# Layer-1 residual operand taken from the resident X tile by SBUF-to-SBUF DMAs instead of a separate fp32 DRAM input

A Trainium2 kernel in raw Bass for eight cores, reviewed for correctness before it was run.

## The reference

~~~python
import numpy as np
import jax
import jax.numpy as jnp
def _softmax(x, axis=-1):
    return jax.nn.softmax(x, axis=axis)
def _gelu(x):
    return jax.nn.gelu(x, approximate=True)
def _silu(x):
    return jax.nn.silu(x)
def _sigmoid(x):
    return jax.nn.sigmoid(x)
def _layernorm(x, axis=-1, eps=1e-5):
    m = jnp.mean(x, axis=axis, keepdims=True)
    v = jnp.var(x, axis=axis, keepdims=True)
    return (x - m) / jnp.sqrt(v + eps)
def _scatter_add(tgt, idx, src, axis=0):
    return tgt.at[idx].add(src)
def _segment_sum(src, seg, n):
    return jax.ops.segment_sum(src, seg, n)
kernel_name = 'mk_seq_postln_d1_jaxref_4096_a33fb0'
def setup_inputs(seed: int = 0):
    np.random.seed(seed)
    _w = jnp.asarray
    def _L0_attn_setup():
        import jax, jax.numpy as jnp
        import numpy as np
        BH = 32
        BW = 32
        key = jax.random.key(seed)
        k1, k2, k3, k4 = jax.random.split(key, 4)
        B, S, K, N = (2, 2048, 4096, 4096)
        data = jax.random.normal(k1, (B, S, K), dtype=jnp.float32)
        weight = jax.random.normal(k2, (N, K), dtype=jnp.float32) * 0.02
        bias = jax.random.normal(k3, (N,), dtype=jnp.float32) * 0.02
        Nb, Kb = (N // BH, K // BW)
        block_on = jax.random.uniform(k4, (Nb, Kb)) < 0.3
        mask = jnp.repeat(jnp.repeat(block_on, BH, axis=0), BW, axis=1).astype(jnp.int32)
        return {'data': data, 'mask': mask, 'weight': weight, 'bias': bias}
    _L0_attn_in = _L0_attn_setup()
    def _L0_ffn_setup():
        import jax, jax.numpy as jnp
        import numpy as np
        E = 8
        R = 16
        TOP_K = 2
        SCALING = 32.0 / 16.0
        D_IN = 4096
        D_OUT = 4096
        key = jax.random.key(seed)
        ks = jax.random.split(key, 6)
        x = jax.random.normal(ks[0], (4, 2048, D_IN), jnp.float32)
        Wb = jax.random.normal(ks[1], (D_OUT, D_IN), jnp.float32) * 0.02
        bias = jax.random.normal(ks[2], (D_OUT,), jnp.float32) * 0.02
        Wr = jax.random.normal(ks[3], (E, D_IN), jnp.float32) * 0.01
        A = jax.random.normal(ks[4], (E, R, D_IN), jnp.float32) * (1.0 / np.sqrt(D_IN))
        Bm = jax.random.normal(ks[5], (E, D_OUT, R), jnp.float32) * 0.01
        return {'x': x, 'Wb': Wb, 'bias': bias, 'Wr': Wr, 'A': A, 'Bm': Bm}
    _L0_ffn_in = _L0_ffn_setup()
    _d = {
        "L0_attn_data": _L0_attn_in["data"],
        "L0_attn_mask": _L0_attn_in["mask"],
        "L0_attn_weight": _L0_attn_in["weight"],
        "L0_attn_bias": _L0_attn_in["bias"],
        "L0_ffn_Wb": _L0_ffn_in["Wb"],
        "L0_ffn_bias": _L0_ffn_in["bias"],
        "L0_ffn_Wr": _L0_ffn_in["Wr"],
        "L0_ffn_A": _L0_ffn_in["A"],
        "L0_ffn_Bm": _L0_ffn_in["Bm"],
    }
    _x0 = _d["L0_attn_data"]
    _d["L0_attn_data"] = jax.random.normal(jax.random.fold_in(jax.random.key(seed), 1), (4, 4096, 4096), dtype=_x0.dtype)
    del _x0
    return _d
def reference(L0_attn_data, L0_attn_mask, L0_attn_weight, L0_attn_bias, L0_ffn_Wb, L0_ffn_bias, L0_ffn_Wr, L0_ffn_A, L0_ffn_Bm):
    def _L0_attn_ref(data, mask, weight, bias):
        import jax, jax.numpy as jnp
        import numpy as np
        BH = 32
        BW = 32
        N, K = weight.shape
        Nb, Kb = (N // BH, K // BW)
        bm = mask.reshape(Nb, BH, Kb, BW).sum(axis=(1, 3)) > 0
        wb = weight.reshape(Nb, BH, Kb, BW) * bm[:, None, :, None].astype(weight.dtype)
        w = wb.reshape(N, K)
        out = jnp.einsum('bsk,nk->bsn', data, w) + bias
        return out
    def _L0_ffn_ref(x, Wb, bias, Wr, A, Bm):
        import jax, jax.numpy as jnp
        import numpy as np
        E = 8
        R = 16
        TOP_K = 2
        SCALING = 32.0 / 16.0
        D_IN = 4096
        D_OUT = 4096
        xf = x.reshape(-1, x.shape[-1])
        T = xf.shape[0]
        logits = xf @ Wr.T
        probs = jax.nn.softmax(logits, axis=-1)
        topk_p, topk_i = jax.lax.top_k(probs, TOP_K)
        topk_p = topk_p / jnp.sum(topk_p, axis=-1, keepdims=True)
        w = jnp.zeros((T, E), xf.dtype).at[jnp.arange(T)[:, None], topk_i].add(topk_p)
        h = jnp.einsum('ti,eri->ter', xf, A)
        lora = jnp.einsum('ter,te,eor->to', h, w, Bm) * SCALING
        base = xf @ Wb.T + bias
        out = (base + lora).reshape(*x.shape[:-1], D_OUT)
        return out
    x = L0_attn_data
    x = _layernorm(x + _L0_attn_ref(x, L0_attn_mask, L0_attn_weight, L0_attn_bias), axis=-1)
    x = _layernorm(x + _L0_ffn_ref(x, L0_ffn_Wb, L0_ffn_bias, L0_ffn_Wr, L0_ffn_A, L0_ffn_Bm), axis=-1)
    return x
~~~

## The kernel before

This version passed the check below.

~~~python
import contextlib
import numpy as np
import ml_dtypes
import concourse.bass as bass
import concourse.mybir as mybir
from concourse.bass_utils import run_bass_kernel_spmd
F32 = mybir.dt.float32
BF16 = mybir.dt.bfloat16
I32 = mybir.dt.int32
AX = mybir.AxisListType.X
ALU = mybir.AluOpType
AF = mybir.ActivationFunctionType
BF = ml_dtypes.bfloat16
D = 4096
KT = D // 128
T = 2048
TW = 512
NTC = T // TW
E = 8
R = 16
ER = E * R
EPS = 1e-5
NCORES = 8
NW = 4
WT = KT + 1
NB = 4
NST = 4
NXR = 4
NSQ = 2
NO = 4
GRP = 4
def make_units():
    u = [(0, n, tc) for tc in range(4) for n in range(GRP)]
    u += [(0, n, tc) for n in range(GRP, KT - GRP) for tc in range(4)]
    u += [(0, n, tc) for tc in range(4) for n in range(KT - GRP, KT)]
    u += [(1, n, tc) for tc in (0, 1) for n in range(GRP)]
    u += [(1, n, tc) for n in range(GRP, KT) for tc in (0, 1)]
    u += [(2, n, tc) for n in range(KT - GRP) for tc in (2, 3)]
    u += [(2, n, tc) for tc in (2, 3) for n in range(KT - GRP, KT)]
    return u
UNITS = make_units()
NO_OF = {u: i + 1 for i, u in enumerate(UNITS)}
L1_UNITS = 128
L2A_END = 192
NUNITS = len(UNITS)
def tile_no(ph, n):
    return ph * KT + n
LAST_OF_TILE = {}
for _i, (_ph, _n, _tc) in enumerate(UNITS):
    LAST_OF_TILE[tile_no(_ph, _n)] = _i + 1
def build_program():
    nc = bass.Bass("TRN2", target_bir_lowering=False,
                   dynamic_dma_scratch_size=8192)
    def dram_in(name, shape, dt=F32):
        return nc.dram_tensor(name, shape, dt, kind="ExternalInput").ap()
    xk = dram_in("xk", [NTC, 8, 128, 4 * TW])
    xr = dram_in("xr", [KT, NTC, 128, TW])
    mask = dram_in("mask", [KT, 128, 4096], I32)
    w0 = dram_in("w0", [KT, 128, KT * 128])
    wb = dram_in("wb", [KT, 128, WT * 128])
    ba = dram_in("ba", [128, KT])
    bf_ = dram_in("bf", [128, KT])
    wr = dram_in("wr", [128, KT * E])
    am = dram_in("am", [128, KT * ER])
    out = nc.dram_tensor("out", [NTC, KT, 128, TW], F32,
                         kind="ExternalOutput").ap()
    rdr = nc.dram_tensor("rdr", [NTC, KT, 128, TW], BF16, kind="Internal").ap()
    udr = nc.dram_tensor("udr", [2, KT, 128, TW], BF16, kind="Internal").ap()
    identc = nc.inline_tensor(np.eye(128, dtype=BF), name="identc").ap()
    onesc = nc.inline_tensor(np.ones((128, 128), dtype=np.float32),
                             name="onesc").ap()
    selm = np.zeros((128, E), dtype=np.float32)
    for j in range(4):
        selm[32 * j:32 * j + E] = np.eye(E, dtype=np.float32)
    selc = nc.inline_tensor(selm, name="selc").ap()
    with contextlib.ExitStack() as st:
        sem = lambda name: st.enter_context(nc.semaphore(name))
        sbuf = lambda name, shape, dt: st.enter_context(
            nc.sbuf_tensor(name, shape, dt))
        psum = lambda name: st.enter_context(
            nc.psum_tensor(name, [128, 512], F32))
        X = sbuf("X", [128, NTC * KT * TW], BF16)
        wt = [sbuf(f"wt{i}", [128, WT * 128], BF16) for i in range(NW)]
        ovA = sbuf("ovA", [128, 4096], BF16)
        ovB = sbuf("ovB", [128, 4096], BF16)
        mstg = [ovA[:, i * 2048:(i + 1) * 2048] for i in range(2)]
        at = ovA[:, :]
        ostg = [ovA[:, i * 1024:(i + 1) * 1024].bitcast(F32) for i in range(NO)]
        xres = [ovB[:, i * 1024:(i + 1) * 1024].bitcast(F32)
                for i in range(NXR)]
        g_t = ovB[:, 0:2048]
        wx = ovB[:, 2048:2560]
        wnx = ovB[:, 2560:3072]
        stg = [sbuf(f"stg{i}", [128, TW], BF16) for i in range(NST)]
        S1 = sbuf("S1", [128, T], F32)
        S2 = sbuf("S2", [128, T], F32)
        sq = [sbuf(f"sq{i}", [128, TW], F32) for i in range(NSQ)]
        tmp = sbuf("tmp", [128, 2 * TW], F32)
        rstd = sbuf("rstd", [128, TW], F32)
        nmr = sbuf("nmr", [128, TW], F32)
        lgT = sbuf("lgT", [128, TW], F32)
        ident = sbuf("ident", [128, 128], BF16)
        onesf = sbuf("onesf", [128, 128], F32)
        sel = sbuf("sel", [128, E], F32)
        bat = sbuf("bat", [128, KT], F32)
        bft = sbuf("bft", [128, KT], F32)
        wrt = sbuf("wrt", [128, KT * E + 24], BF16)
        bs = sbuf("bs", [128, 4], F32)
        q = sbuf("q", [128, 4], F32)
        m1 = sbuf("m1", [128, 4], F32)
        dlt = sbuf("dlt", [128, 4 * E], F32)
        exr = sbuf("exr", [128, 4 * E], F32)
        lm = sbuf("lm", [128, 4 * E], F32)
        m2 = sbuf("m2", [128, 4], F32)
        msk = sbuf("msk", [128, 4 * E], F32)
        wv = sbuf("wv", [128, 4 * E], F32)
        smr = sbuf("smr", [128, 4], F32)
        rsr = sbuf("rsr", [128, 4], F32)
        wn = sbuf("wn", [128, 4 * E], BF16)
        pm = [psum(f"pm{i}") for i in range(NB)]
        ph_ = psum("ph")
        plog = psum("plog")
        pstA = psum("pstA")
        pstB = psum("pstB")
        def xt(tc, kt):
            o = (tc * KT + kt) * TW
            return X[:, o:o + TW]
        def xpiece(tc, p):
            o = (tc * KT + 4 * p) * TW
            return X[:, o:o + 4 * TW]
        s_x = [[sem(f"s_x{tc}_{p}") for p in range(8)] for tc in range(NTC)]
        s_r = [[sem(f"s_r{tc}_{p}") for p in range(8)] for tc in range(NTC)]
        s_w = [sem(f"s_w{i}") for i in range(NW)]
        s_mask = [sem(f"s_mask{i}") for i in range(2)]
        s_xres = [sem(f"s_xres{i}") for i in range(NXR)]
        s_spill = [sem(f"s_spill{i}") for i in range(NST)]
        s_urel = [sem(f"s_urel{i}") for i in range(NST)]
        s_out = [sem(f"s_out{i}") for i in range(NO)]
        s_at = sem("s_at")
        s_wr = sem("s_wr")
        s_const = [sem(f"s_const{i}") for i in range(5)]
        s_zero = sem("s_zero")
        s_mred = sem("s_mred")
        s_wm = sem("s_wm")
        s_unit = sem("s_unit")
        s_evict = sem("s_evict")
        s_s1 = sem("s_s1")
        s_sq = sem("s_sq")
        s_s2 = sem("s_s2")
        s_st = sem("s_st")
        s_var = sem("s_var")
        s_ln = sem("s_ln")
        s_rstd = sem("s_rstd")
        s_x1 = sem("s_x1")
        s_h = sem("s_h")
        s_lg = sem("s_lg")
        s_lgc = sem("s_lgc")
        s_tok = sem("s_tok")
        s_dlt = sem("s_dlt")
        s_exp = sem("s_exp")
        s_wn = sem("s_wn")
        s_wexp = sem("s_wexp")
        s_wx = sem("s_wx")
        s_g = sem("s_g")
        s_fin = sem("s_fin")
        s_v = sem("s_v")
        block = st.enter_context(nc.Block())
        @block.gpsimd
        def _(g):
            def load_mask(n):
                for h in range(2):
                    k = 2 * n + h
                    if k >= 2:
                        g.wait_ge(s_mred, k - 1)
                    g.dma_start(mstg[h], mask[n, :, h * 2048:(h + 1) * 2048]
                                ).then_inc(s_mask[h], 16)
            def load_w(ph, n):
                i = tile_no(ph, n)
                if i >= NW:
                    g.wait_ge(s_unit, LAST_OF_TILE[i - NW])
                if ph == 0:
                    g.dma_start(wt[i % NW][:, 0:KT * 128], w0[n, :, :]
                                ).then_inc(s_w[i % NW], 16)
                else:
                    g.dma_start(wt[i % NW][:, :], wb[n, :, :]
                                ).then_inc(s_w[i % NW], 16)
            def load_x(tc, p):
                g.dma_start(xpiece(tc, p), xk[tc, p, :, :]
                            ).then_inc(s_x[tc][p], 16)
            load_mask(0)
            load_w(0, 0)
            for p in range(8):
                load_x(0, p)
            load_mask(1)
            load_w(0, 1)
            for p in range(4):
                load_x(1, p)
            load_mask(2)
            load_w(0, 2)
            for p in range(4, 8):
                load_x(1, p)
            load_mask(3)
            load_w(0, 3)
            for tc in (2, 3):
                for p in range(8):
                    load_x(tc, p)
            for n in range(GRP, KT):
                load_mask(n)
                load_w(0, n)
            g.wait_ge(s_mred, 2 * KT)
            g.dma_start(at, am).then_inc(s_at, 16)
            g.wait_ge(s_zero, 1)
            g.dma_start(wrt[:, 0:KT * E], wr).then_inc(s_wr, 16)
            for ph in (1, 2):
                for n in range(KT):
                    load_w(ph, n)
        @block.sync
        def _(sy):
            sy.dma_start(bat[:, :], ba).then_inc(s_const[0], 16)
            sy.dma_start(bft[:, :], bf_).then_inc(s_const[1], 16)
            sy.dma_start(ident[:, :], identc).then_inc(s_const[2], 16)
            sy.dma_start(onesf[:, :], onesc).then_inc(s_const[3], 16)
            sy.dma_start(sel[:, :], selc).then_inc(s_const[4], 16)
            def reload(tc):
                sy.wait_ge(s_unit, NO_OF[(0, KT - 1, tc)])
                for p in range(8):
                    for kt in range(4 * p, 4 * p + 4):
                        i = NO_OF[(0, kt, tc)] - 1
                        sy.wait_ge(s_spill[i % NST], 16 * (i // NST + 1))
                    sy.dma_start(
                        xpiece(tc, p).rearrange("p (k t) -> p k t", t=TW),
                        rdr[tc, 4 * p:4 * p + 4, :, :].transpose([1, 0, 2])
                    ).then_inc(s_r[tc][p], 16)
            for i in range(L1_UNITS):
                _ph, n, tc = UNITS[i]
                if i >= NXR:
                    sy.wait_ge(s_evict, i - NXR + 1)
                sy.dma_start(xres[i % NXR], xr[n, tc, :, :]
                             ).then_inc(s_xres[i % NXR], 16)
                for c in range(3):
                    if i + 1 - NXR == NO_OF[(0, KT - 1, c)]:
                        reload(c)
            reload(3)
            for k in range(64 + 64):
                if k < 64:
                    i = NO_OF[(1, k % KT, k // KT)] - 1
                    sy.wait_ge(s_spill[i % NST], 16 * (i // NST + 1))
                    if k >= NST:
                        sy.wait_ge(s_fin, k - NST + 1)
                    else:
                        sy.wait_ge(s_spill[k % NST], 16 * (L2A_END // NST))
                        sy.wait_ge(s_s1, L2A_END)
                        sy.wait_ge(s_sq, L2A_END)
                    sy.dma_start(stg[k % NST][:, :], udr[k // KT, k % KT, :, :]
                                 ).then_inc(s_urel[k % NST], 16)
                if k >= NST:
                    j = k - NST
                    sy.wait_ge(s_fin, j + 1)
                    sy.dma_start(out[j // KT, j % KT, :, :], ostg[j % NO]
                                 ).then_inc(s_out[j % NO], 16)
            for j in range(124, 128):
                sy.wait_ge(s_fin, j + 1)
                sy.dma_start(out[j // KT, j % KT, :, :], ostg[j % NO]
                             ).then_inc(s_out[j % NO], 16)
            for s in s_out:
                sy.wait_ge(s, 16 * 128 // NO)
        @block.tensor
        def _(t):
            def stats(k, tc):
                t.wait_ge(s_s1, NO_OF[(0, KT - 1, tc)] if k < 4 else
                          NO_OF[(1 if tc < 2 else 2, KT - 1, tc)])
                t.wait_ge(s_s2, NO_OF[(0, KT - 1, tc)] if k < 4 else
                          NO_OF[(1 if tc < 2 else 2, KT - 1, tc)])
                if k == 0:
                    t.wait_ge(s_const[3], 16)
                else:
                    t.wait_ge(s_var, k)
                t.matmul(pstA[:, :], onesf[:, :], S1[:, tc * TW:(tc + 1) * TW],
                         start=True, stop=True)
                t.matmul(pstB[:, :], onesf[:, :], S2[:, tc * TW:(tc + 1) * TW],
                         start=True, stop=True).then_inc(s_st, 1)
            def low_rank(tc):
                if tc == 0:
                    t.wait_ge(s_at, 16)
                    t.wait_ge(s_wr, 16)
                else:
                    t.wait_ge(s_g, tc)
                for kt in range(KT):
                    if kt % 2 == 0:
                        t.wait_ge(s_x1, tc * 16 + kt // 2 + 1)
                    mm = t.matmul(ph_[:, :], at[:, kt * ER:(kt + 1) * ER],
                                  xt(tc, kt), start=(kt == 0),
                                  stop=(kt == KT - 1))
                mm.then_inc(s_h, 1)
                for kt in range(KT):
                    j = kt % 4
                    mm = t.matmul(plog[32 * j:32 * j + 32, :],
                                  wrt[:, kt * E:kt * E + 32], xt(tc, kt),
                                  start=(kt < 4), stop=(kt >= KT - 4))
                mm.then_inc(s_lg, 1)
            def by_token(tc):
                if tc == 0:
                    t.wait_ge(s_const[4], 16)
                t.wait_ge(s_lgc, tc + 1)
                for b in range(4):
                    mm = t.matmul(pstA[:, b * E:(b + 1) * E],
                                  lgT[:, b * 128:(b + 1) * 128], sel[:, :],
                                  start=True, stop=True)
                mm.then_inc(s_tok, 1)
            def expand(tc):
                if tc == 0:
                    t.wait_ge(s_const[2], 16)
                t.wait_ge(s_wn, tc + 1)
                for b in range(4):
                    mm = t.matmul(plog[:, b * 128:(b + 1) * 128],
                                  wnx[:, b * ER:(b + 1) * ER], ident[:, :],
                                  start=True, stop=True)
                mm.then_inc(s_wexp, 1)
            for i, (ph, n, tc) in enumerate(UNITS):
                slot = tile_no(ph, n) % NW
                w = wt[slot]
                first = ph > 0 and n == 0
                if ph == 1 and n == 0:
                    low_rank(tc)
                if (ph, n, tc) == (2, 0, 2):
                    low_rank(2)
                    t.wait_ge(s_lgc, 3)
                if (ph, n, tc) == (2, 0, 3):
                    low_rank(3)
                if ph == 0:
                    t.wait_ge(s_wm, n + 1)
                else:
                    t.wait_ge(s_w[slot], 16 * (tile_no(ph, n) // NW + 1))
                if i >= NB:
                    t.wait_ge(s_evict, i - NB + 1)
                bank = pm[i % NB]
                for kt in range(KT):
                    if ph == 0 and n == 0 and kt % 4 == 0:
                        t.wait_ge(s_x[tc][kt // 4], 16)
                    mm = t.matmul(bank[:, :], w[:, kt * 128:(kt + 1) * 128],
                                  xt(tc, kt), start=(kt == 0),
                                  stop=(ph == 0 and kt == KT - 1))
                    if first and kt == 5:
                        by_token(tc)
                    if first and kt == 28:
                        expand(tc)
                if ph > 0:
                    if first:
                        t.wait_ge(s_g, tc + 1)
                    mm = t.matmul(bank[:, :], w[:, KT * 128:(KT + 1) * 128],
                                  g_t[:, tc * TW:(tc + 1) * TW],
                                  start=False, stop=True)
                mm.then_inc(s_unit, 1)
                no = i + 1
                if no == 117:
                    stats(0, 0)
                if no == 122:
                    stats(1, 1)
                if no == 135:
                    stats(2, 2)
                if no == 144:
                    stats(3, 3)
                if no == 195:
                    stats(4, 0)
                if no == 212:
                    stats(5, 1)
                if no == 253:
                    stats(6, 2)
            stats(7, 3)
        @block.vector
        def _(v):
            vn = [0]
            def step(inst):
                inst.then_inc(s_v, 1)
                vn[0] += 1
                v.wait_ge(s_v, vn[0])
            def mask_tile(n):
                for h in range(2):
                    v.wait_ge(s_mask[h], 16 * (n + 1))
                    v.tensor_reduce(
                        bs[:, 2 * h:2 * h + 2].unsqueeze(2),
                        mstg[h].rearrange("p (b e) -> p b e", e=1024),
                        AX, ALU.add).then_inc(s_mred, 1)
                v.wait_ge(s_mred, 2 * n + 2)
                step(v.tensor_scalar(q[:, :], bs[:, :], 0.0, None, ALU.is_gt))
                slot = n % NW
                v.wait_ge(s_w[slot], 16 * (n // NW + 1))
                w = wt[slot][:, 0:KT * 128].rearrange("p (k m) -> p k m", m=128)
                for b in range(4):
                    wsl = w[:, :, b * 32:(b + 1) * 32]
                    mm = v.tensor_scalar(wsl, wsl, q[:, b:b + 1], None, ALU.mult)
                    if b < 3:
                        mm.then_inc(s_v, 1)
                        vn[0] += 1
                    else:
                        v.wait_ge(s_v, vn[0])
                        mm.then_inc(s_wm, 1)
            def evict(i):
                ph, n, tc = UNITS[i]
                bank = pm[i % NB]
                v.wait_ge(s_unit, i + 1)
                if ph == 2:
                    dst = xt(tc - 2, n)
                else:
                    dst = stg[i % NST][:, :]
                    if i >= NST:
                        v.wait_ge(s_s1, i - NST + 1)
                        v.wait_ge(s_sq, i - NST + 1)
                        v.wait_ge(s_spill[i % NST], 16 * (i // NST))
                if ph == 0:
                    v.wait_ge(s_xres[i % NXR], 16 * (i // NXR + 1))
                    v.scalar_tensor_tensor(
                        dst, bank[:, :], bat[:, n:n + 1], xres[i % NXR],
                        ALU.add, ALU.add).then_inc(s_evict, 1)
                else:
                    v.scalar_tensor_tensor(
                        dst, bank[:, :], bft[:, n:n + 1], xt(tc, n),
                        ALU.add, ALU.add).then_inc(s_evict, 1)
                sl = slice(tc * TW, (tc + 1) * TW)
                v.wait_ge(s_evict, i + 1)
                v.wait_ge(s_s1, i)
                if n == 0:
                    v.tensor_copy(S1[:, sl], dst).then_inc(s_s1, 1)
                else:
                    v.tensor_tensor(S1[:, sl], S1[:, sl], dst,
                                    ALU.add).then_inc(s_s1, 1)
                v.wait_ge(s_sq, i + 1)
                v.wait_ge(s_s2, i)
                if n == 0:
                    v.tensor_copy(S2[:, sl], sq[i % NSQ][:, :]
                                  ).then_inc(s_s2, 1)
                else:
                    v.tensor_tensor(S2[:, sl], S2[:, sl], sq[i % NSQ][:, :],
                                    ALU.add).then_inc(s_s2, 1)
            def moments(k):
                v.wait_ge(s_st, k + 1)
                if k > 4:
                    v.wait_ge(s_fin, (k - 4) * KT)
                step(v.tensor_scalar(nmr[:, :], pstA[:, :], 1.0 / D, None,
                                     ALU.mult))
                step(v.tensor_tensor(tmp[:, 0:TW], nmr[:, :], nmr[:, :],
                                     ALU.mult))
                step(v.scalar_tensor_tensor(rstd[:, :], pstB[:, :], 1.0 / D,
                                            tmp[:, 0:TW], ALU.mult,
                                            ALU.subtract))
                v.tensor_scalar(rstd[:, :], rstd[:, :], 0.0, EPS,
                                ALU.max, ALU.add).then_inc(s_var, 1)
                v.wait_ge(s_rstd, k + 1)
                step(v.tensor_tensor(nmr[:, :], nmr[:, :], rstd[:, :],
                                     ALU.mult))
            def normalise(tc, p):
                if p % 2 == 0:
                    v.wait_ge(s_r[tc][p // 2], 16)
                o = (tc * KT + 2 * p) * TW
                xs = X[:, o:o + 2 * TW].rearrange("p (k t) -> p k t", t=TW)
                ts = tmp[:, :].rearrange("p (k t) -> p k t", t=TW)
                step(v.tensor_tensor(
                    ts, xs,
                    rstd[:, :].unsqueeze(1).broadcast_to([128, 2, TW]),
                    ALU.mult))
                v.tensor_tensor(
                    xs, ts, nmr[:, :].unsqueeze(1).broadcast_to([128, 2, TW]),
                    ALU.subtract).then_inc(s_x1, 1)
                v.wait_ge(s_x1, tc * 16 + p + 1)
            def copy_logits(tc):
                v.wait_ge(s_lg, tc + 1)
                if tc:
                    v.wait_ge(s_tok, tc)
                v.tensor_copy(lgT[:, :], plog[:, :]).then_inc(s_lgc, 1)
            def route(tc):
                v.wait_ge(s_tok, tc + 1)
                lg = pstA[:, 0:4 * E].rearrange("p (b e) -> p b e", e=E)
                d3 = dlt[:, :].rearrange("p (b e) -> p b e", e=E)
                lm3 = lm[:, :].rearrange("p (b e) -> p b e", e=E)
                wv3 = wv[:, :].rearrange("p (b e) -> p b e", e=E)
                wide = lambda a: a[:, :].unsqueeze(2).broadcast_to([128, 4, E])
                step(v.reduce_max(m1[:, :].unsqueeze(2), lg, axis=AX))
                v.tensor_tensor(d3, lg, wide(m1), ALU.subtract
                                ).then_inc(s_dlt, 1)
                v.wait_ge(s_dlt, tc + 1)
                step(v.tensor_scalar(lm[:, :], dlt[:, :], 0.0, -1e30,
                                     ALU.is_ge, ALU.mult))
                step(v.tensor_tensor(lm[:, :], lm[:, :], dlt[:, :], ALU.add))
                step(v.reduce_max(m2[:, :].unsqueeze(2), lm3, axis=AX))
                step(v.tensor_tensor(
                    msk[:, :].rearrange("p (b e) -> p b e", e=E), d3, wide(m2),
                    ALU.is_ge))
                v.wait_ge(s_exp, tc + 1)
                step(v.tensor_tensor(wv[:, :], exr[:, :], msk[:, :], ALU.mult))
                step(v.reduce_sum(smr[:, :].unsqueeze(2), wv3, axis=AX))
                step(v.reciprocal(rsr[:, :], smr[:, :]))
                step(v.scalar_tensor_tensor(
                    wn[:, :].rearrange("p (b e) -> p b e", e=E), wv3, 2.0,
                    wide(rsr), ALU.mult, ALU.mult))
                if tc:
                    v.wait_ge(s_wexp, tc)
                v.tensor_copy(
                    wnx.rearrange("p (c r) -> p c r", r=R),
                    wn[:, :].unsqueeze(2).broadcast_to([128, 4 * E, R])
                ).then_inc(s_wn, 1)
            def weigh(tc):
                v.wait_ge(s_wx, tc + 1)
                v.wait_ge(s_h, tc + 1)
                v.tensor_tensor(g_t[:, tc * TW:(tc + 1) * TW], ph_[:, :], wx,
                                ALU.mult).then_inc(s_g, 1)
            def final(j):
                tc, n = j // KT, j % KT
                if tc < 2:
                    v.wait_ge(s_urel[j % NST], 16 * (j // NST + 1))
                    src = stg[j % NST][:, :]
                else:
                    src = xt(tc - 2, n)
                if j == 0:
                    v.wait_ge(s_h, 4)
                if j >= NO:
                    v.wait_ge(s_out[j % NO], 16 * (j // NO))
                step(v.tensor_tensor(ostg[j % NO], src, rstd[:, :], ALU.mult))
                v.tensor_tensor(ostg[j % NO], ostg[j % NO], nmr[:, :],
                                ALU.subtract).then_inc(s_fin, 1)
            v.memset(wrt[:, KT * E:KT * E + 24], 0.0).then_inc(s_zero, 1)
            v.wait_ge(s_const[0], 16)
            v.wait_ge(s_const[1], 16)
            fin = 0
            for i, (ph, n, tc) in enumerate(UNITS):
                no = i + 1
                if ph == 0 and tc == 0 and n < GRP:
                    mask_tile(n)
                if ph > 0 and n == 0:
                    if ph == 1 and tc == 0:
                        normalise(1, 14)
                        normalise(1, 15)
                    copy_logits(tc)
                    route(tc)
                    weigh(tc)
                evict(i)
                if no <= 4 * (KT - GRP) - 2 and no >= 14 and (no + 2) % 4 == 0 \
                        and (no + 2) // 4 < KT - GRP:
                    mask_tile((no + 2) // 4)
                if no in (108, 110, 112, 114):
                    mask_tile(KT - GRP + (no - 108) // 2)
                if no == 117:
                    moments(0)
                if 118 <= no <= 123:
                    for p in range(3 * (no - 118), min(16, 3 * (no - 117))):
                        normalise(0, p)
                if no == 123:
                    moments(1)
                if 124 <= no <= 128:
                    for p in range(3 * (no - 124), min(14, 3 * (no - 123))):
                        normalise(1, p)
                if no == 135:
                    moments(2)
                if 136 <= no <= 143:
                    normalise(2, 2 * (no - 136))
                    normalise(2, 2 * (no - 136) + 1)
                if no == 144:
                    moments(3)
                if 145 <= no <= 152:
                    normalise(3, 2 * (no - 145))
                    normalise(3, 2 * (no - 145) + 1)
                if no == 195:
                    moments(4)
                if no == 212:
                    moments(5)
                if 196 <= no <= 211 or 213 <= no <= 228:
                    final(fin)
                    final(fin + 1)
                    fin += 2
                if no == 253:
                    moments(6)
                if 254 <= no <= 255:
                    for _ in range(4):
                        final(fin)
                        fin += 1
            while fin < 96:
                final(fin)
                fin += 1
            moments(7)
            while fin < 128:
                final(fin)
                fin += 1
        @block.scalar
        def _(sc):
            from concourse.hw_specs import get_activation_tables
            for idx, (nm, funcs) in enumerate(
                    get_activation_tables(nc.m.arch).items()):
                if nm == "natural_log_exp_and_others":
                    sc.add_instruction(mybir.InstLoadActFuncSet(
                        name=nc.get_next_instruction_name(),
                        act_func_set_id=idx, ins=[], outs=[]))
                    break
            def deviation(k):
                sc.wait_ge(s_var, k + 1)
                sc.activation(rstd[:, :], rstd[:, :], AF.Ln).then_inc(s_ln, 1)
                sc.wait_ge(s_ln, k + 1)
                sc.activation(rstd[:, :], rstd[:, :], AF.Exp, scale=-0.5
                              ).then_inc(s_rstd, 1)
            def exponentials(tc):
                sc.wait_ge(s_dlt, tc + 1)
                sc.activation(exr[:, :], dlt[:, :], AF.Exp).then_inc(s_exp, 1)
                sc.wait_ge(s_wexp, tc + 1)
                if tc:
                    sc.wait_ge(s_g, tc)
                sc.activation(wx, plog[:, :], AF.Copy).then_inc(s_wx, 1)
            for i, (ph, n, tc) in enumerate(UNITS):
                no = i + 1
                if ph > 0 and n == 0:
                    exponentials(tc)
                src = xt(tc - 2, n) if ph == 2 else stg[i % NST][:, :]
                sc.wait_ge(s_evict, no)
                if i >= NSQ:
                    sc.wait_ge(s_s2, i - NSQ + 1)
                sc.activation(sq[i % NSQ][:, :], src, AF.Square
                              ).then_inc(s_sq, 1)
                if ph == 0:
                    sc.dma_start(rdr[tc, n, :, :], src
                                 ).then_inc(s_spill[i % NST], 16)
                if ph == 1:
                    sc.dma_start(udr[tc, n, :, :], src
                                 ).then_inc(s_spill[i % NST], 16)
                if no in (117, 123, 135, 144, 195, 212, 253):
                    deviation((117, 123, 135, 144, 195, 212, 253).index(no))
            deviation(7)
    return nc
def kernel(L0_attn_data, L0_attn_mask, L0_attn_weight, L0_attn_bias,
           L0_ffn_Wb, L0_ffn_bias, L0_ffn_Wr, L0_ffn_A, L0_ffn_Bm):
    f32 = lambda a: np.asarray(a, dtype=np.float32)
    cont = np.ascontiguousarray
    x = f32(L0_attn_data).reshape(NCORES, NTC, TW, D)
    w0 = f32(L0_attn_weight).reshape(KT, 128, 128, 32).transpose(0, 2, 3, 1)
    mask = np.asarray(L0_attn_mask, dtype=np.int32).reshape(
        KT, 4, 32, 128, 32).transpose(0, 3, 1, 2, 4)
    wb = f32(L0_ffn_Wb).reshape(KT, 128, KT, 128).transpose(0, 3, 2, 1)
    bm = f32(L0_ffn_Bm).reshape(E, KT, 128, R).transpose(1, 0, 3, 2)
    wb = np.concatenate([wb, bm.reshape(KT, ER, 1, 128)], axis=2)
    common = {
        "mask": cont(mask.reshape(KT, 128, 4096)),
        "w0": cont(w0.reshape(KT, 128, KT * 128)),
        "wb": cont(wb.reshape(KT, 128, WT * 128)),
        "ba": cont(f32(L0_attn_bias).reshape(KT, 128).T),
        "bf": cont(f32(L0_ffn_bias).reshape(KT, 128).T),
        "wr": cont(f32(L0_ffn_Wr).reshape(E, KT, 128).transpose(2, 1, 0)
                   .reshape(128, KT * E)),
        "am": cont(f32(L0_ffn_A).reshape(ER, KT, 128).transpose(2, 1, 0)
                   .reshape(128, KT * ER)),
    }
    in_maps = []
    for c in range(NCORES):
        m = dict(common)
        xc = x[c]
        m["xk"] = cont(xc.reshape(NTC, TW, 128, 8, 4).transpose(0, 3, 2, 4, 1)
                       .reshape(NTC, 8, 128, 4 * TW))
        m["xr"] = cont(xc.reshape(NTC, TW, KT, 128).transpose(2, 0, 3, 1))
        in_maps.append(m)
    nc = build_program()
    res = run_bass_kernel_spmd(nc, in_maps, core_ids=list(range(NCORES)))
    shards = [np.asarray(r["out"]).transpose(0, 3, 1, 2).reshape(T, D)
              for r in res.results]
    full = np.concatenate(shards, axis=0)
    return full.reshape(L0_attn_data.shape[0], L0_attn_data.shape[1], D)
~~~

## The change

The kernel already holds every activation chunk in SBUF as bf16 in `X`, so the fp32 residual copy `xr` is a second read of the same data from DRAM. The change removes `xr` and builds each residual tile from `X` with four SBUF-to-SBUF DMAs. Each of them unfolds one partition row (32 features by 512 tokens) into 32 partitions of `xres`. The residual slots become bf16, the sync queue waits for the X pieces before its first read of each chunk, and the vector engine waits for 64 increments per slot use.

~~~diff
--- before.py
+++ after.py
@@ -53,9 +53,8 @@
                    dynamic_dma_scratch_size=8192)
     def dram_in(name, shape, dt=F32):
         return nc.dram_tensor(name, shape, dt, kind="ExternalInput").ap()
     xk = dram_in("xk", [NTC, 8, 128, 4 * TW])
-    xr = dram_in("xr", [KT, NTC, 128, TW])
     mask = dram_in("mask", [KT, 128, 4096], I32)
     w0 = dram_in("w0", [KT, 128, KT * 128])
     wb = dram_in("wb", [KT, 128, WT * 128])
     ba = dram_in("ba", [128, KT])
@@ -85,10 +84,9 @@
         ovB = sbuf("ovB", [128, 4096], BF16)
         mstg = [ovA[:, i * 2048:(i + 1) * 2048] for i in range(2)]
         at = ovA[:, :]
         ostg = [ovA[:, i * 1024:(i + 1) * 1024].bitcast(F32) for i in range(NO)]
-        xres = [ovB[:, i * 1024:(i + 1) * 1024].bitcast(F32)
-                for i in range(NXR)]
+        xres = [ovB[:, i * TW:(i + 1) * TW] for i in range(NXR)]
         g_t = ovB[:, 0:2048]
         wx = ovB[:, 2048:2560]
         wnx = ovB[:, 2560:3072]
         stg = [sbuf(f"stg{i}", [128, TW], BF16) for i in range(NST)]
@@ -234,10 +232,18 @@
             for i in range(L1_UNITS):
                 _ph, n, tc = UNITS[i]
                 if i >= NXR:
                     sy.wait_ge(s_evict, i - NXR + 1)
-                sy.dma_start(xres[i % NXR], xr[n, tc, :, :]
-                             ).then_inc(s_xres[i % NXR], 16)
+                if i % GRP == 0 and i < NTC * GRP:
+                    for p in range(8):
+                        sy.wait_ge(s_x[tc][p], 16)
+                o = tc * KT * TW
+                for b in range(4):
+                    sy.dma_start(
+                        xres[i % NXR][32 * b:32 * b + 32, :],
+                        X[4 * n + b:4 * n + b + 1, o:o + KT * TW].rearrange(
+                            "p (k t) -> p k t", t=TW)
+                    ).then_inc(s_xres[i % NXR], 16)
                 for c in range(3):
                     if i + 1 - NXR == NO_OF[(0, KT - 1, c)]:
                         reload(c)
             reload(3)
@@ -407,9 +413,9 @@
                         v.wait_ge(s_s1, i - NST + 1)
                         v.wait_ge(s_sq, i - NST + 1)
                         v.wait_ge(s_spill[i % NST], 16 * (i // NST))
                 if ph == 0:
-                    v.wait_ge(s_xres[i % NXR], 16 * (i // NXR + 1))
+                    v.wait_ge(s_xres[i % NXR], 64 * (i // NXR + 1))
                     v.scalar_tensor_tensor(
                         dst, bank[:, :], bat[:, n:n + 1], xres[i % NXR],
                         ALU.add, ALU.add).then_inc(s_evict, 1)
                 else:
@@ -649,9 +655,8 @@
         m = dict(common)
         xc = x[c]
         m["xk"] = cont(xc.reshape(NTC, TW, 128, 8, 4).transpose(0, 3, 2, 4, 1)
                        .reshape(NTC, 8, 128, 4 * TW))
-        m["xr"] = cont(xc.reshape(NTC, TW, KT, 128).transpose(2, 0, 3, 1))
         in_maps.append(m)
     nc = build_program()
     res = run_bass_kernel_spmd(nc, in_maps, core_ids=list(range(NCORES)))
     shards = [np.asarray(r["out"]).transpose(0, 3, 1, 2).reshape(T, D)
~~~

## The check

The check is the build for the chip, then a run in the instruction-level simulator with its race detector on. The run must end, and the outputs must be finite and agree with the reference within bounds. The ways it can end:

A. it passes
B. a data race: two accesses to the same memory (SBUF, PSUM or DRAM) that nothing orders, a PSUM bank conflict among them
C. a semaphore race: a wait that different increments can meet, or an increment or clear that is not ordered with a wait and can change what the wait sees
D. deadlock or hang: instructions wait on each other for ever, whether the build finds the cycle, the simulator stops, or the run times out
E. NaN or inf turns up in an output or on the way
F. wrong values: finite, but they differ from the reference by more than the check allows
G. a read of memory that was never written or still holds another tile's data, or an access out of bounds
H. the build refuses the kernel: no space, an operand or instruction that the hardware rules do not allow, or a check of the builder such as low-precision accumulation
I. the chip stops the program with an error

## The review, before the run

**Layout.** `xk` puts feature `32*p + kt` at partition p, k-tile kt. Output tile n, row m is feature `128*n + m`, which is partition `4n + m//32`, k-tile `m % 32`. The source `X[4 * n + b:4 * n + b + 1, o:o + KT * TW]` sent to `xres[...][32 * b:32 * b + 32, :]` matches this. All 128 rows of a slot are written, so there is no uninitialised read.

**X load against residual read.** The guard fires at i = 0, 4, 8, 12, where tc = 0, 1, 2, 3. It waits for all eight `s_x[tc][p]`, and later trips inherit it by program order. This is safe.

**Deadlock.** GpSimd queues the chunk-1 loads behind `load_mask(1)` and `load_mask(2)`. These need mask tiles 0 and 1, hence at most `evict(0)`. `load_mask(3)` needs `mask_tile(2)`, hence `evict(1)`. Both evictions need only chunk 0. The chunk 2 and 3 loads follow without further waits. There is no cycle.

**s_xres counts.** Four DMAs of 16 give 64 per use, against `64 * (i // NXR + 1)`. The next use of a slot waits for `s_evict >= i - 3`, so the previous 64 have been consumed. The wait needs all four increments, so their order does not matter.

**ovB overlay.** The slots now cover columns 0:2048, which `g_t` shares. `weigh(0)` comes after `evict(127)` on the vector engine, and each `evict(i)` waits for its `s_xres` count before it reads the slot and for `s_evict` at i + 1 after it, so this is safe.

**Numerics.** The residual is now rounded to bf16, but the sum was already stored as bf16 in `stg`. This should stay inside the bounds.

**Build.** The source shape is [1, 32, 512] and the destination is [32, 512]. Element counts agree and both slowest non-unit dims are 32. A strict shape check in the builder could refuse the pair, and nothing shown settles that.

**Residual read of X against `reload`.** This ordering is new. Before the change, only the matmuls read layer-1 X, so `sy.wait_ge(s_unit, NO_OF[(0, KT - 1, tc)])` was enough before overwriting it. Now the xres DMAs read it too.

- The last units are tc0 = 113..116, tc1 = 117..120, tc2 = 121..124, tc3 = 125..128.
- `reload(0)` runs at i = 119, after `s_evict >= 116`. `reload(1)` runs at i = 123, after 120. `reload(2)` runs at i = 127, after 124. An eviction follows its `s_xres` wait, so all residual reads of those chunks are complete.
- `reload(3)` stands after the loop. The last `s_evict` value sync has waited for is 124. It then waits for `s_unit >= 128`.
- On the tensor engine, unit 128 waits only for `s_evict >= 127 - 4 + 1 = 124`. The stats at 117 and 122 wait for `s_s1` of 116 and 120. None of this implies that units 125..128 were evicted.
- The `s_spill` waits for pieces 0..6 of tc 3 concern k-tiles 0..27, that is i = 12..15, then 19, 23, up to 111. Only piece 7 waits for the spills of i = 124..127.

So `reload(3)` pieces 0..6 write `X[:, tc 3, kt 0..27]` on all partitions. The xres DMAs for i = 124..127 read `X` partitions 112..127 of chunk 3, all 32 k-tiles. No semaphore orders the two.

They share the sync queue, but the Trainium skill ("DMA: Bandwidth & Descriptors") says nothing orders DMAs across the 16 engines and that the completion semaphore is the ordering available. Sync never waits on `s_xres`, and its `s_evict` chain stops four units short.

In time, the small copies probably finish during the last unit's 32 matmuls, so values would likely be right. A happens-before detector still reports the write after an unordered read. A wait for `s_evict >= 128` before `reload(3)` would close it.

The place that deserves least trust is `reload(3)` against the last four residual copies.

Chances: A 13%, B 62%, C 5%, D 2%, E 1%, F 2%, G 1%, H 13%, I 1%.

Forecast: B

## The result

The version failed with a data race.

~~~text
RaceCondition: Single-core race (core 0)
WRITE(X) without proper synchronization with prior op READ(X) that updates s_xres0 to 2000, but this WRITE only waited on s_xres0 >= 1984. Both are SDMA packets (numbered per (queue, engine) ring, over the whole run, in the order their producers registered them): prior is packets on HWDGE queue of SP (qSPDynamicHW) engines 0,1,2,3,4,5,6,7,8,9,10,11,12,13,14,15 (#517 on engine 0); current is packets on HWDGE queue of SP (qSPDynamicHW) engines 0,1,2,3,4,5,6,7,8,9,10,11,12,13,14,15 (#541 on engine 0): the two DMAs spray these bytes over their engines differently (or the simulator does not know wh [cut]
Prior Instruction I-1134 :  SP DMACopy out=[dt.bfloat16@ovB_set:[[4096, 32], [1, 1], [1, 512]]] in=[dt.bfloat16@X_set+7389184:[[65536, 1], [512, 32], [1, 512]]] queue=qSPDynamicHW mode=Copy oob_is_err=True cce_op=AluOpType.bypass single_packet=False ant_dge_precooked=False  update:S[s_xres0]+=16
Current Instruction I-1199 :  SP DMACopy out=[dt.bfloat16@X_set+49152:[[65536, 128], [512, 4], [1, 512]]] in=[dt.bfloat16@rdr_set+6291456:[[512, 128], [65536, 4], [1, 512]]] queue=qSPDynamicHW mode=Copy oob_is_err=True cce_op=AluOpType.bypass single_packet=False ant_dge_precooked=True  update:S[s_r3_0]+=16
~~~

## The repair

A later version passed the same check. Against the failing version:

~~~diff
--- before.py
+++ after.py
@@ -220,7 +220,7 @@
             sy.dma_start(onesf[:, :], onesc).then_inc(s_const[3], 16)
             sy.dma_start(sel[:, :], selc).then_inc(s_const[4], 16)
             def reload(tc):
-                sy.wait_ge(s_unit, NO_OF[(0, KT - 1, tc)])
+                sy.wait_ge(s_evict, NO_OF[(0, KT - 1, tc)])
                 for p in range(8):
                     for kt in range(4 * p, 4 * p + 4):
                         i = NO_OF[(0, kt, tc)] - 1
~~~

## Why

**The fault.** The change gave layer-1 `X` a second reader. The residual copies on the sync queue now read `X[4 * n + b:4 * n + b + 1, o:o + KT * TW]`. `reload` still began with `sy.wait_ge(s_unit, NO_OF[(0, KT - 1, tc)])`, which says that the matmuls have finished with that chunk, not that its residual copies have.

**The two instructions in the message.** The prior one reads at `X_set+7389184`. With 65536 elements per partition row this is 112 × 65536 + 49152, so partition 112 and chunk 49152 / 16384 = 3. Since `4 * n + b` is 112, n = 28 and b = 0. Unit (0, 28, 3) has index i = 124, and 124 % 4 = 0 gives slot `s_xres0`.

The 31 earlier uses of that slot gave 31 × 64 = 1984 increments. The first of the four copies at i = 124 raises it to 2000, which is the value printed.

The current one writes `X_set+49152` on 128 partitions and reads `rdr_set+6291456`. A chunk of `rdr` is 32 × 128 × 512 = 2097152 elements, so this is chunk 3. With `s_r3_0` it is piece 0 of `reload(3)`. It overwrites k-tiles 0..3 of every partition, 112 included.

**Why nothing orders them.** The last `s_evict` wait in the sync loop is at i = 127 and asks for 124. That covers units i = 0..123, of which slot 0's last is i = 120. This is why the detector credits the write with `s_xres0 >= 1984` and no more.

`s_unit >= 128` adds nothing. Unit 128 on the tensor engine waits for `s_evict` of 127 − 4 + 1 = 124 only. Pieces 0..6 wait for spills of i = 12..15 and then up to i = 111. Only piece 7 waits for the spills of i = 124..127.

So the sixteen copies of i = 124..127 stand unordered against pieces 0..6. The message reports one such pair.

Sharing the SP queue does not help. The skill page's rule splits a DMA by the slowest dimension that is not of size 1. That is the 32 k-tiles on the copy's source and the 128 partitions on the reload, so the two DMAs split the same bytes over their engines differently. The message gives this as one possibility; its text is cut in the middle of the other.

**The repair.** The one changed line waits on `s_evict` instead of `s_unit`. For chunk 3 it asks for 128. Each layer-1 eviction first waits for `s_xres[i % NXR]` at `64 * (i // NXR + 1)`, which needs all four copies complete.

The chain is therefore copy completion, vector wait, `s_evict`, sync wait. It is a real ordering, not a silenced report. It also keeps the old guarantee, because `evict(i)` waits for `s_unit` at i + 1.

For chunks 0..2 the new line repeats what the loop already has: `reload` runs there at i = 119, 123 and 127, after `s_evict` waits of 116, 120 and 124. It adds no cycle, since all copies, and the reloads of chunks 0 and 1 that the vector engine needs before `evict(127)`, are issued before `reload(3)`.

The layout, the 64-count, the bf16 slots, the `s_x` guard and the removal of `xr` did not have to change. All of them remain in the version that passed.

**Not settled.** The run does not show whether any wrong value was actually read, since the detector reports the missing order.

## On a chip

It could do harm: a late residual copy of units 125..128 would read reloaded layer-1 sums in place of the input, giving wrong values with no error. The Trainium skill's DMA page states that nothing orders DMAs across the 16 engines and that the ordering a kernel author has is the completion semaphore. The copies are issued ahead of the wait for the last unit's matmuls, so the overlap may be rare; no chip run is shown.

## The review in hindsight

The review was right, and it named the pair that the tool reported: `reload(3)` against the residual copies of i = 124..127.

The deciding step was to notice that layer-1 `X` had gained a reader ("Before the change, only the matmuls read layer-1 X") and then to test the old wait against that reader chunk by chunk. Chunks 0..2 were closed by the `s_evict` waits of the loop. Chunk 3 was not, because `reload(3)` stands after the loop, whose last wait is 124.

It then closed the two ways out. Unit 128 on the tensor engine waits for `s_evict` of 124 only, and the spill waits of pieces 0..6 stop at i = 111. It also did not accept the shared queue as an order.

Its suggested wait, `s_evict >= 128`, is what the repair gives for chunk 3.

The 13% on a build refusal over the [1, 32, 512] and [32, 512] shapes was not borne out: the tool message prints the DMA with both patterns. The remark that the copies probably finish during the last unit's 32 matmuls was an estimate, and no run shows it.

## What to carry to other kernels

When a change adds a reader to a buffer, find every later write of that buffer and ask whether its wait covers the new reader as well as the old one. Check the code after a loop separately: a wait that trails by the slot count leaves the last few trips uncovered; here it reaches 124 of 128. Two DMAs on one queue are not ordered by that when they split the same bytes over engines differently; carry the order through a semaphore that the completed read leads to.
